# A change to a kernel

A Trainium2 kernel in raw Bass. Each change is traced through the code before it is run; then its result is given, and at the end why.

## The inputs

From the reference program:

~~~python
kernel_name = 'mk_flamingo_gated_d1_seqx_r4_1cbab5'
~~~

The reference program's inputs, by name, type and shape:

~~~text
x: float32 [2, 1024, 256]
ctx_1024: float32 [2, 64, 256]
g_xattn: float32 [1]
g_ffn: float32 [1]
L0_xattn_Wq: float32 [256, 1024]
L0_xattn_Wk: float32 [256, 1024]
L0_xattn_Wv: float32 [256, 1024]
L0_xattn_Wo: float32 [1024, 256]
L0_xattn_bo: float32 [256]
L0_ffn_gate_w: float32 [256, 8]
L0_ffn_w1: float32 [8, 256, 1024]
L0_ffn_b1: float32 [8, 1024]
L0_ffn_w2: float32 [8, 1024, 256]
L0_ffn_b2: float32 [8, 256]
~~~

## The kernel

This version passes the check below. Parts that the changes do not touch are left out, as marked.

~~~python
import concourse.bass as bass
from concourse import mybir
from contextlib import ExitStack
def gated_cross_attention_moe_kernel(nc, x, ctx_tokens, g_xattn, g_ffn, Wq, Wk, Wv, Wo, bo,
                                     gate_w, w1, b1, w2, b2, out):
    f32 = mybir.dt.float32
    f32r = mybir.dt.float32r
    u32 = mybir.dt.uint32
    i32 = mybir.dt.int32
    ALU = mybir.AluOpType
    ACT = mybir.ActivationFunctionType
    AX = mybir.AxisListType.X
    ds = bass.ds
    P = 128
    B, S, D = x.shape
    M = ctx_tokens.shape[1]
    HD = Wq.shape[1]
    DH = 64
    H = HD // DH
    E, _, F = w1.shape
    TOP = 2
    NT = B * S // P
    TB = S // P
    KD = D // P
    NP = HD // P
    NF = F // P
    HM = H * M
    CH = 512
    NCH = S // CH
    BANK = 512
# ... lines 31 to 37 left out
    def place(name, shape, dtype=f32, at=None):
        size = 4
        for n in shape[1:]:
            size *= n
        offset = cursor[0] if at is None else at[0]
        t = nc.alloc_sbuf_tensor_at(name, shape, dtype, offset=offset)
        (cursor if at is None else at)[0] = offset + (size + 31) // 32 * 32
        return t
    xt = place("xt", [P, NT, D])
    yT_hi = place("yT_hi", [P, KD, NT * P], f32r)
    yT_lo = place("yT_lo", [P, KD, NT * P], f32r)
    ident = place("ident", [P, P])
    gate_sb = place("gate_sb", [P, KD, E])
# ... lines 51 to 70 left out
    repb = place("repb", [P, KD, P])
    lg = place("lg", [P, E])
# ... lines 73 to 83 left out
    ones_row = place("ones_row", [1, P])
# ... lines 85 to 90 left out
    warm = place("warm", [1, 2])
    cursor[0] = (cursor[0] + 63) // 64 * 64
    first = [cursor[0]]
    wq_sb = place("wq_sb", [P, KD, HD], at=first)
    wk_sb = place("wk_sb", [P, KD, HD], at=first)
    wv_sb = place("wv_sb", [P, KD, HD], at=first)
    wo_sb = place("wo_sb", [P, NP, D], at=first)
    wqT = place("wqT", [P, NP, D], at=first)
    kT_sb = place("kT_sb", [P, NP, B, M], at=first)
    vT_sb = place("vT_sb", [P, NP, B, M], at=first)
    ctx_sb = place("ctx_sb", [P, D], at=first)
    ctxT = place("ctxT", [P, KD, P], at=first)
    first2 = [cursor[0]]
    stage_w1 = [place("stage_w1_0", [P, KD, F], at=first2)]
    stage_w2 = [place("stage_w2_0", [P, NF, D], at=first2)]
    w1_hi = [place("w1_hi_0", [P, KD, F], f32r, at=first2)]
    w1_lo = [place("w1_lo_0", [P, KD, F], f32r, at=first2)]
    w2_hi = [place("w2_hi_0", [P, NF, D], f32r, at=first2)]
    w2_lo = [place("w2_lo_0", [P, NF, D], f32r, at=first2)]
    first3 = [first2[0]]
    oT = place("oT", [P, KD, S], at=first2)
    yb = place("yb", [P, 2, D], at=first3)
    assert first3[0] <= first2[0]
    second = [max(first[0], first2[0])]
    second2 = [second[0]]
# ... lines 116 to 121 stand in the diff
    pT_lo = place("pT_lo", [P, 2, NP, P], f32r, at=second)
    xT_hi = place("xT_hi", [P, 2, KD, P], f32r, at=second)
    xT_lo = place("xT_lo", [P, 2, KD, P], f32r, at=second)
    xn = place("xn", [P, 2, D], at=second)
    stage_w1.append(place("stage_w1_1", [P, KD, F], at=second2))
    stage_w2.append(place("stage_w2_1", [P, NF, D], at=second2))
    w1_hi.append(place("w1_hi_1", [P, KD, F], f32r, at=second2))
# ... lines 129 to 135 stand in the diff
    def as_f32(ap):
        return ap.bitcast(f32)
    stack = ExitStack()
    with stack:
        ps = stack.enter_context(nc.psum_tensor("ps", [P, 8, BANK], f32))
        def sem(name):
            return stack.enter_context(nc.semaphore(name))
        ld_ctx, ld_wq, ld_wv, ld_wo = (sem("ld_" + n) for n in ("ctx", "wq", "wv", "wo"))
        ld_wk = [sem(f"ld_wk_{i}") for i in range(2)]
        ld_x = [sem(f"ld_x_{i}") for i in range(3)]
        ld_g, ld_bo, ld_gate, ld_b12 = sem("ld_g"), sem("ld_bo"), sem("ld_gate"), sem("ld_b12")
        ident_ready, zeros_ready, rows_ready = sem("ident_ready"), sem("zeros_ready"), sem("rows_ready")
        warm_ready, guess_ready = sem("warm_ready"), sem("guess_ready")
        tanh_done, tg_spread, tg_ready = sem("tanh_done"), sem("tg_spread"), sem("tg_ready")
        grp_done, grp_act, grp_dve = sem("grp_done"), sem("grp_act"), sem("grp_dve")
        grp_hi = sem("grp_hi")
        stats_done, ln_step, pool_step = sem("stats_done"), sem("ln_step"), sem("pool_step")
        ln_ready, xc_ready = sem("ln_ready"), sem("xc_ready")
        xn_ready, xT_done, xhi_ready, xlo_ready = (
            sem(n) for n in ("xn_ready", "xT_done", "xhi_ready", "xlo_ready"))
        scores_done, head_done, max_done, sub_done, exp_done, sum_done, recip_done, mul_done = (
            sem(n) for n in ("scores_done", "head_done", "max_done", "sub_done", "exp_done", "sum_done",
                             "recip_done", "mul_done"))
        pT_done, phi_ready, plo_ready, out_done, x1_done = (
            sem(n) for n in ("pT_done", "phi_ready", "plo_ready", "out_done", "x1_done"))
        y_ready, yT_done, yhi_ready, ylo_ready = (
            sem(n) for n in ("y_ready", "yT_done", "yhi_ready", "ylo_ready"))
        rep_ready, logits_done, idx_ready, gap_ready, gap_done, sel_ready = (
            sem(n) for n in ("rep_ready", "logits_done", "idx_ready", "gap_ready", "gap_done", "sel_ready"))
        y_rstd = sem("y_rstd")
        staged_w1 = [sem("staged_w1_0"), sem("staged_w1_1")]
        staged_w2 = [sem("staged_w2_0"), sem("staged_w2_1")]
        w_hi_done, w_lo_done = sem("w_hi_done"), sem("w_lo_done")
        h_done, gelu_done, hhi_ready, hlo_ready, w2_done = (
# ... lines 170 to 176 stand in the diff
            if q + 1 == NQ:
                return []
            if q > 0:
                return [(c, f)]
            n = c * NF + f
            return [(i // NF, i % NF) for i in range(sum(PIECES[:n]), sum(PIECES[:n + 1]))]
# ... lines 183 to 185 left out
        def sum_is_through(eng, b, c):
            eng.wait_ge(w2_done, ((b * TOP + TOP - 1) * NCH + c + 1) * NF + FREE_SPLITS)
            if b > 0:
                eng.wait_ge(oTT_done, (b - 1) * (TB // 2) + (c + 1) * (TB // 2 // NCH))
# ... lines 190 to 196 left out
        oT0_ready, oT1_ready, oTT_done, x2_done, stored = (
            sem(n) for n in ("oT0_ready", "oT1_ready", "oTT_done", "x2_done", "stored"))
# ... lines 199 to 215 left out
        def a_part(w, i):
            b, half, odd = i // 4, i // 2 % 2, i % 2
# ... lines 218 to 225 left out
        ROUTE0 = 14
        Y_PARTS = [(0, 4), (4, 8), (8, 12), (12, 16)]
        X_PARTS = [(0, TB // 2), (TB // 2, TB), (TB, NT)]
        def run_steps(step):
            for s in STEPS:
                step(s, s % 2)
# ... lines 232 to 238 left out
        def _(sp):
            def load_x(i, t0, t1):
                sp.dma_start(xt[:, t0:t1, :],
                             xf[t0 * P:t1 * P, :].rearrange("(t p) d -> p t d", p=P)).then_inc(ld_x[i], 16)
            sp.dma_start(ctx_sb[:, :], ctx_tokens.rearrange("b m d -> (b m) d")).then_inc(ld_ctx, 16)
            for i in range(2):
                cols = slice(i * HD // 2, (i + 1) * HD // 2)
                sp.dma_start(wk_sb[:, :, cols], Wk.rearrange("(k p) n -> p k n", p=P)[:, :, cols]).then_inc(ld_wk[i], 16)
            load_x(0, 0, TB // 2)
            sp.dma_start(wq_sb[:, :, :], Wq.rearrange("(k p) n -> p k n", p=P)).then_inc(ld_wq, 16)
            sp.dma_start(wv_sb[:, :, :], Wv.rearrange("(k p) n -> p k n", p=P)).then_inc(ld_wv, 16)
            load_x(1, TB // 2, TB)
            sp.dma_start(wo_sb[:, :, :], Wo.rearrange("(k p) n -> p k n", p=P)).then_inc(ld_wo, 16)
            load_x(2, TB, NT)
            sp.dma_start(gate_sb[:, :, :], gate_w.rearrange("(k p) e -> p k e", p=P)).then_inc(ld_gate, 16)
            sp.dma_start(b1T[:, :, :], b1.rearrange("e (f p) -> p e f", p=P), allow_slow_non_contiguous=True).then_inc(ld_b12, 16)
            sp.dma_start(b2T[:, :, :], b2.rearrange("e (k p) -> p e k", p=P), allow_slow_non_contiguous=True).then_inc(ld_b12, 16)
            sp.wait_ge(grp_done, len(groups))
            for q in range(NQ):
                b, slot = q // TOP, q % TOP
                if q < TOP:
                    sp.wait_ge(*((x1_done, 1) if slot == 0 else (out_done, NT)))
                else:
# ... lines 262 to 269 stand in the diff
                sp.wait_ge(x2_done, i + 1)
                sp.dma_start(out[ds(i * 2 * P, 2 * P), :].rearrange("(t p) d -> p t d", p=P),
                             xt[:, ds(i * 2, 2), :]).then_inc(stored, 16)
            sp.wait_ge(stored, 16 * (NT // 2))
        @block.gpsimd
        def _(pool):
# ... lines 276 to 279 left out
            nc.gpsimd.memset(ones_row[:, :], 1.0).then_inc(rows_ready, 1)
            for e in range(E):
                last = nc.gpsimd.memset(iota[:, e:e + 1], float(e))
            last.then_inc(rows_ready, 1)
            pn = [0]
            def link(ins):
                pn[0] += 1
                ins.then_inc(pool_step, 1)
                pool.wait_ge(pool_step, pn[0])
            def newton(t0, t1, rstd, var, guess):
# ... lines 290 to 293 left out
                link(ts(v, var[:, t0:t1], -0.5, None, ALU.mult))
                for _ in range(3):
                    link(tt(u, v, r, ALU.mult))
                    link(tt(u, u, r, ALU.mult))
                    link(ts(u, u, 1.5, None, ALU.add))
                    link(tt(r, u, r, ALU.mult))
            def y_rstds(i):
# ... lines 301 to 307 stand in the diff
                    q = (par - 1) % 2
                    pool.wait_ge(recip_done, t + 1)
                    pr = sx[:, q, :].rearrange("p (h m) -> p h m", m=M)
# ... lines 311 to 313 left out
                if active(t) and t >= 2:
# ... lines 315 to 317 left out
                    tile = xt[:, ds(t, 1), :].rearrange("p o d -> p (o d)")
                    nc.gpsimd.tensor_tensor(xn[:, par, :], tile, mean1[:, ds(t, 1)].broadcast_to([P, D]),
                                            ALU.subtract).then_inc(xc_ready, 1)
                    pool.wait_ge(xc_ready, t - 1)
                    nc.gpsimd.tensor_tensor(xn[:, par, :], xn[:, par, :], rstd1[:, ds(t, 1)].broadcast_to([P, D]),
                                            ALU.mult).then_inc(xn_ready, 1)
                if s == 0:
                    newton(*X_PARTS[1], rstd1, ve_x, 1)
                if s == 4:
# ... lines 327 to 334 stand in the diff
                pool.wait_ge(xc_ready, NT - 2 + t - TB + 1)
                nc.gpsimd.tensor_tensor(yb[:, t % 2, :], yb[:, t % 2, :], rstd2[:, t:t + 1].broadcast_to([P, D]),
                                        ALU.mult).then_inc(y_ready, 1)
        @block.scalar
        def _(act):
# ... lines 340 to 342 left out
            def y_high(t, bank, c0, until):
                act.wait_ge(yT_done, until)
                for k in range(KD):
                    last = nc.scalar.activation(yT_hi[:, k, t * P:(t + 1) * P],
                                                ps[:, bank, c0 + k * P:c0 + (k + 1) * P],
                                                ACT.Copy, accum_out=ysum[:, k, t:t + 1])
                last.then_inc(yhi_ready, 1)
            def route(b):
                act.wait_ge(gap_ready, b + 1)
# ... lines 352 to 358 stand in the diff
                act.wait_ge(staged_w2[0], 16)
                act.wait_ge(sel_ready, 1)
                nc.scalar.activation(w2_hi[0][:, rows, :], stage_w2[0][:, rows, :], ACT.Copy,
                                     scale=swt[:, 0:1]).then_inc(w_hi_done, 1)
            act.wait_ge(rows_ready, 1)
            nc.scalar.activation(warm[:, 0:1], ones_row[:, 0:1], ACT.Exp)
            act.wait_ge(ld_g, 32)
            nc.scalar.activation(tg_row[:, :], gg[:, :], ACT.Tanh).then_inc(tanh_done, 1)
            def group(kind, i):
                n = number[(kind, i)]
                bank = ps[:, GRP_BANK[(kind, i)], :]
# ... lines 370 to 389 left out
            def step(s, par):
                t = s - 2
                if active(t):
                    for half in range(2):
                        act.wait_ge(pT_done, 2 * t + half + 1)
                        if half == 0:
                            wait_pos(act, out_done, t - 1)
                        nc.scalar.activation(pT_hi[:, par, 4 * half:4 * half + 4, :],
                                             ps[:, 4 + half, :].rearrange("p (m i) -> p m i", m=4),
                                             ACT.Copy).then_inc(phi_ready, 1)
                t = s - 1
                if active(t):
                    q = (par - 1) % 2
                    act.wait_ge(sub_done, t + 1)
# ... lines 404 to 408 left out
                if active(t) and t >= 2:
# ... lines 410 to 412 left out
                    nc.scalar.activation(xT_hi[:, q, :, :], ps[:, 7, 0:D].rearrange("p (k i) -> p k i", k=KD),
                                         ACT.Copy).then_inc(xhi_ready, 1)
# ... lines 415 to 426 stand in the diff
                t = s
                if active(t):
                    act.wait_ge(max_done, t + 1)
                    wait_pos(act, pT_done, 2 * (t - 1))
                    for h in range(H // 2, H):
                        c0 = h * M
                        last = nc.scalar.activation(sx[:, par, c0:c0 + M], ps[:, 2 * par + 1, c0 - BANK:c0 - BANK + M],
                                                    ACT.Exp, bias=mx[:, par, h:h + 1],
                                                    accum_out=sm[:, par, h:h + 1])
# ... lines 436 to 443 stand in the diff
                nc.scalar.activation(oT[:, 0, c * CH:(c + 1) * CH], ps[:, 2 * c, :], ACT.Identity,
                                     bias=b2sel[:, b, 0:1]).then_inc(oT0_ready, 1)
            act.sem_inc(gelu_done, FREE_BANKS)
            for q in range(NQ):
                b, slot = q // TOP, q % TOP
                if slot == 0 and b > 0:
                    for c in range(NCH):
                        finish(b - 1, c)
                if slot == TOP - 1 and b + 1 < B:
                    act.wait_ge(sel_ready, b + 2)
                def chunk(c):
                    for f in range(NF):
# ... lines 456 to 470 stand in the diff
                                                 ACT.Copy).then_inc(w_hi_done, 1)
# ... lines 472 to 479 stand in the diff
                over_chunks(act, q, chunk)
            finish(B - 1, 1)
        @block.vector
        def _(dve):
            ln = [0]
            def link(ins):
                ln[0] += 1
                ins.then_inc(ln_step, 1)
                dve.wait_ge(ln_step, ln[0])
            def norm(t0, t1, mean, rstd, var, parts=range(4)):
                tiles, n = slice(t0, t1), t1 - t0
# ... lines 491 to 494 left out
                if 0 in parts:
                    tt(d, me, mo, ALU.subtract)
                    tt(m, me, mo, ALU.add)
                    link(tt(v, ce, co, ALU.add))
                    ts(m, m, 0.5, None, ALU.mult)
                    tt(d, d, d, ALU.mult)
                    link(ts(v, v, 1.0 / D, EPS, ALU.mult, ALU.add))
# ... lines 502 to 516 left out
            def x_norm(i, parts=range(4)):
# ... lines 518 to 521 left out
                if 3 in parts:
                    dve.sem_inc(ln_ready, 1)
                else:
                    dve.sem_inc(guess_ready, 1)
# ... lines 526 to 549 left out
            def x_split(t):
                q = t % 2
                src = ps[:, 7, 0:D].rearrange("p (k i) -> p k i", k=KD)
                dve.wait_ge(xT_done, t + 1)
                nc.vector.tensor_copy(xT_hi[:, q, :, :], src).then_inc(xhi_ready, 1)
                dve.wait_ge(xhi_ready, t + 1)
# ... lines 556 to 561 stand in the diff
            x_tile(0)
            x_tile(1)
            dve.wait_ge(tg_spread, 1)
            nc.vector.tensor_copy(tg[:, :], ps[:, 7, 0:2]).then_inc(tg_ready, 1)
# ... lines 566 to 571 left out
            x_stats(1, range(TB // 2, TB))
            x_norm(1, (0,))
            def step(s, par):
                t = s - LAG
                if active(t):
                    tile = xt[:, ds(t, 1), :].rearrange("p o d -> p (o d)")
                    q = (par + 1) % 2
                    dve.wait_ge(out_done, t + 1)
                    nc.vector.tensor_tensor(tile, ps[:, 6, q * D:(q + 1) * D], tile, ALU.add).then_inc(x1_done, 1)
                    dve.wait_ge(x1_done, t + 1)
# ... lines 582 to 587 stand in the diff
                        dve.wait_ge(phi_ready, 2 * t + half + 1)
                        nc.vector.tensor_tensor(pT_lo[:, par, 4 * half:4 * half + 4, :],
                                                ps[:, 4 + half, :].rearrange("p (m i) -> p m i", m=4),
                                                as_f32(pT_hi[:, par, 4 * half:4 * half + 4, :]),
                                                ALU.subtract).then_inc(plo_ready, 1)
                t = s - 1
                if active(t):
# ... lines 595 to 599 left out
                    dve.wait_ge(head_done, t + 1)
# ... lines 601 to 606 left out
                if active(t) and t >= 2:
                    q = (par + 1) % 2
                    if s in Y_WITH_X:
                        dve.wait_ge(yhi_ready, Y_WITH_X[s] + 1)
                    dve.wait_ge(xhi_ready, t + 1)
                    nc.vector.tensor_tensor(xT_lo[:, q, :, :], ps[:, 7, 0:D].rearrange("p (k i) -> p k i", k=KD),
# ... lines 613 to 620 stand in the diff
                    sc = ps[:, 2 * par:2 * par + 2, :].rearrange("p a (h m) -> p (a h) m", m=M)
                    nc.vector.tensor_reduce(mx[:, par, :], sc, AX, ALU.max, negate=True).then_inc(max_done, 1)
                if s in Y_AFTER:
                    y_low(Y_AFTER[s], 7, D, Y_AFTER[s] + 1)
                t = s
                if active(t):
                    dve.wait_ge(max_done, t + 1)
                    wait_pos(dve, pT_done, 2 * (t - 1))
                    nc.vector.tensor_tensor(sx[:, par, 0:BANK].rearrange("p (h m) -> p h m", m=M),
                                            sc[:, 0:H // 2, :],
                                            mx[:, par, 0:H // 2].unsqueeze(2).broadcast_to([P, H // 2, M]),
                                            ALU.add).then_inc(sub_done, 1)
# ... lines 633 to 635 left out
                    for odd in range(2):
                        group(LATE[s][0], LATE[s][1] + odd)
                if s in (2, 4):
# ... lines 639 to 659 stand in the diff
                norm(t0, t1, mean2, rstd2, ve_y, (0,))
                dve.sem_inc(guess_ready, 1)
            def y_tile(t):
# ... lines 663 to 666 left out
            def y_low(t, bank, c0, until):
                dve.wait_ge(yhi_ready, until)
                nc.vector.tensor_tensor(yT_lo[:, :, t * P:(t + 1) * P],
                                        ps[:, bank, c0:c0 + D].rearrange("p (k i) -> p k i", k=KD),
                                        as_f32(yT_hi[:, :, t * P:(t + 1) * P]), ALU.subtract).then_inc(ylo_ready, 1)
            def route_means(b):
                link(nc.vector.tensor_reduce(rep[:, :], ysum[:, :, b * TB:(b + 1) * TB], AX, ALU.add))
# ... lines 674 to 680 stand in the diff
                dve.wait_ge(idx_ready, b + 1)
                link(nc.vector.tensor_copy(idxf[:, :], idx[:, b, 0:TOP]))
                nc.vector.tensor_tensor(hot[:, :, :], iota[:, :].unsqueeze(1).broadcast_to([P, TOP, E]),
                                        idxf[:, :].unsqueeze(2).broadcast_to([P, TOP, E]), ALU.is_equal)
            def route_shares(b):
                sw = swt[:, b * TOP:(b + 1) * TOP]
# ... lines 687 to 690 left out
                link(nc.vector.tensor_scalar(share[:, 1:2], gap[:, 1:2], -0.5, 0.5, ALU.mult, ALU.add))
                nc.vector.tensor_tensor(b1m[:, :, :, :], b1T[:, :, :].rearrange("p e f -> p f e").unsqueeze(1).broadcast_to([P, TOP, NF, E]),
                                        hot[:, :, :].unsqueeze(2).broadcast_to([P, TOP, NF, E]), ALU.mult)
                link(nc.vector.tensor_scalar(sw, share[:, :], tg[:, 1:2], None, ALU.mult))
                nc.vector.tensor_reduce(b1sel[:, b, :, :], b1m[:, :, :, :], AX, ALU.add)
                nc.vector.tensor_scalar(mix[:, 0, :], hot[:, 0, :], sw[:, 0:1], None, ALU.mult)
                link(nc.vector.tensor_scalar(mix[:, 1, :], hot[:, 1, :], sw[:, 1:2], None, ALU.mult))
                link(nc.vector.tensor_tensor(mix[:, 2, :], mix[:, 0, :], mix[:, 1, :], ALU.add))
                link(nc.vector.tensor_tensor(b2m[:, :, :], b2T[:, :, :].rearrange("p e k -> p k e"),
                                             mix[:, 2, :].unsqueeze(1).broadcast_to([P, KD, E]), ALU.mult))
                link(nc.vector.tensor_reduce(b2sel[:, b, :], b2m[:, :, :], AX, ALU.add))
                dve.sem_inc(sel_ready, 1)
            def w1_low(half):
                cols = slice(half * F // 2, (half + 1) * F // 2)
                dve.wait_ge(w_hi_done, half + 1)
                nc.vector.tensor_tensor(w1_lo[0][:, :, cols], stage_w1[0][:, :, cols],
                                        as_f32(w1_hi[0][:, :, cols]), ALU.subtract).then_inc(w_lo_done, 1)
            def w2_low(half):
                rows = slice(half * NF // 2, (half + 1) * NF // 2)
                dve.wait_ge(w_hi_done, 2 + half + 1)
                nc.vector.scalar_tensor_tensor(w2_lo[0][:, rows, :], stage_w2[0][:, rows, :], swt[:, 0:1],
                                               as_f32(w2_hi[0][:, rows, :]), ALU.mult,
                                               ALU.subtract).then_inc(w_lo_done, 1)
            run_steps(step)
# ... lines 715 to 722 stand in the diff
                if n == LOGITS_AT:
                    route_pick(1)
                if n == SHARES_AT:
                    route_shares(1)
            def second_residual(pair):
                tiles = xt[:, 2 * pair:2 * pair + 2, :]
                dve.wait_ge(oTT_done, pair + 1)
                nc.vector.tensor_tensor(tiles, ps[:, 6 + pair % 2, :].rearrange("p (t d) -> p t d", t=2), tiles,
                                        ALU.add).then_inc(x2_done, 1)
            def finish(b, c):
# ... lines 733 to 739 stand in the diff
                    for c in range(NCH):
                        finish(b - 1, c)
                def chunk(c):
                    for f in range(NF):
                        n = (c + q * NCH) * NF + f
                        dve.wait_ge(gelu_done, n + 1 + FREE_BANKS)
                        dve.wait_ge(w2_done, n + 1)
                        nc.vector.tensor_copy(h_hi[:, f % 4, :], gel[:, f % 2, :]).then_inc(hhi_ready, 1)
                        dve.wait_ge(hhi_ready, n + 1)
                        nc.vector.tensor_tensor(h_lo[:, f % 4, :], gel[:, f % 2, :], as_f32(h_hi[:, f % 4, :]),
                                                ALU.subtract).then_inc(hlo_ready, 1)
                        for pc, pf in pieces(q, c, f):
                            nxt, i = 1 - slot, (pc + q * NCH) * NF + pf
                            dve.wait_ge(w_hi_done, PIECES0 + i * 2 + 1)
                            nc.vector.tensor_tensor(w1_lo[nxt][:, ds(pc, 1), pf * P:(pf + 1) * P],
                                                    stage_w1[nxt][:, ds(pc, 1), pf * P:(pf + 1) * P],
                                                    as_f32(w1_hi[nxt][:, ds(pc, 1), pf * P:(pf + 1) * P]),
                                                    ALU.subtract).then_inc(w_lo_done, 1)
                            dve.wait_ge(w_hi_done, PIECES0 + i * 2 + 2)
                            nc.vector.scalar_tensor_tensor(w2_lo[nxt][:, pf, ds(pc * P, P)],
                                                           stage_w2[nxt][:, pf, ds(pc * P, P)], swt[:, q + 1:q + 2],
                                                           as_f32(w2_hi[nxt][:, pf, ds(pc * P, P)]), ALU.mult,
                                                           ALU.subtract).then_inc(w_lo_done, 1)
# ... lines 763 to 774 left out
        def _(pe):
            mm = nc.tensor.matmul
# ... lines 777 to 780 left out
            def three(acc, hi_w, lo_w, hi_x, lo_x, start, stop):
                mm(acc, hi_w, hi_x, start=start, stop=False)
                mm(acc, hi_w, lo_x, start=False, stop=False)
                return mm(acc, lo_w, hi_x, start=False, stop=stop)
            def group(kind, i):
# ... lines 786 to 789 left out
                if kind == "ctxT":
                    pe.wait_ge(ident_ready, 1)
                    pe.wait_ge(ld_ctx, 16)
                    for k in range(KD):
                        last = nc.tensor.transpose(bank[:, k * P:(k + 1) * P], ctx_sb[:, k * P:(k + 1) * P], ident[:, :])
                if kind in ("kT", "vT"):
# ... lines 796 to 798 left out
                    for m in range(4):
                        for k in range(KD):
                            c0 = (4 * i + m) * P
                            last = mm(bank[:, m * P:(m + 1) * P], w_sb[:, k, c0:c0 + P], ctxT[:, k, :],
                                      start=(k == 0), stop=(k == KD - 1))
                if kind == "wqT":
                    pe.wait_ge(ld_wq, 16)
                    for m in range(2):
                        for k in range(KD):
                            c0 = (2 * i + m) * P
                            last = nc.tensor.transpose(bank[:, (m * KD + k) * P:(m * KD + k + 1) * P],
                                                       wq_sb[:, k, c0:c0 + P], ident[:, :])
                last.then_inc(grp_done, 1)
# ... lines 812 to 818 left out
            def score_pair(i):
                b, half = i // 4, i // 2 % 2
                banks = two_banks("A", i)
                wait_group_read(pe, "kT", half)
                wait_group_read(pe, "wqT", 2 * half + 1)
                for ct in range(KD):
                    for m in range(4):
                        for odd in range(2):
                            r = slice(odd * DH, (odd + 1) * DH)
                            c0 = (ct * 4 + m) * M
                            last = mm(banks[odd][:, c0:c0 + M], wqT[r, 4 * half + m, ct * P:(ct + 1) * P],
                                      kT_sb[r, 4 * half + m, b, :], start=True, stop=True)
                            if ct == KD - 1 and m == 3:
                                last.then_inc(grp_done, 1)
            def value_pair(i):
                b, half = i // 4, i // 2 % 2
                banks = two_banks("VW", i)
                pe.wait_ge(ld_wo, 16)
                wait_group_read(pe, "vT", half)
                for c in range(2):
                    for pos in range(2):
                        m = 4 * half + 2 * c + pos
                        for odd in range(2):
                            r = slice(odd * DH, (odd + 1) * DH)
                            biased = m == 0 and odd == 0
                            last = mm(banks[odd][pos * M:(pos + 1) * M, c * D:(c + 1) * D], vT_sb[r, m, b, :],
                                      wo_sb[r, m, :], start=True, stop=not biased)
                            if c == 1 and pos == 1:
                                last.then_inc(grp_done, 1)
# ... lines 848 to 858 left out
            mm(ps[:, 7, 0:2], ones_row[:, :], tg_row[:, :], start=True, stop=True).then_inc(tg_spread, 1)
# ... lines 860 to 862 left out
            def step(s, par):
                t = s - 2
                if active(t):
# ... lines 866 to 868 left out
                    for half in range(2):
                        wait_pos(pe, plo_ready, 2 * t + half - 1)
                        for m in range(4):
                            c0 = (4 * half + m) * P
# ... lines 873 to 880 stand in the diff
                    q = (par + 1) % 2
                    pe.wait_ge(xn_ready, t + 1)
                    wait_pos(pe, xlo_ready, t)
                    if t == 0:
                        pe.wait_ge(tg_ready, 1)
                    wait_pos(pe, ylo_ready, len([1 for at in (Y_WITH_X, Y_AFTER) for n in at if n < s]))
                    if s in Y_WITH_X:
                        y_transpose(Y_WITH_X[s], 7, D)
                    for k in range(KD):
                        last = nc.tensor.transpose(ps[:, 7, k * P:(k + 1) * P], xn[:, q, k * P:(k + 1) * P], ident[:, :])
                    last.then_inc(xT_done, 1)
# ... lines 892 to 894 left out
                if active(t):
                    if t == 2:
                        wait_group_read(pe, "VW", 3)
                    if t == TB:
                        wait_group_read(pe, "A", 7)
                    if s - 1 in LATE:
                        wait_group_read(pe, LATE[s - 1][0], LATE[s - 1][1] + 1)
# ... lines 902 to 907 stand in the diff
                            wait_group_read(pe, "A", 3 if t == 1 else 2 * c + 1)
                        for k in range(KD):
                            lo, hi = xT_lo[:, par, k, :], xT_hi[:, par, k, :]
                            wh, wl = (w[:, k, ds(boff + c * BANK, BANK)] for w in (a_hi, a_lo))
                            last = three(ps[:, 2 * par + c, :], hi, lo, wh, wl, k == 0, k == KD - 1)
                    last.then_inc(scores_done, 1)
                if s == 0:
# ... lines 915 to 917 left out
                    pe.wait_ge(sub_done, 1)
                    pe.wait_ge(head_done, 1)
                    value_pair(2)
                if s in LATE:
                    pe.wait_ge(sub_done, s)
                    pe.wait_ge(head_done, s)
                    (score_pair if LATE[s][0] == "A" else value_pair)(LATE[s][1])
                if s in Y_AFTER:
                    pe.wait_ge(xlo_ready, s + 2)
# ... lines 927 to 929 left out
                if active(t):
                    if t == TB:
                        wait_group_read(pe, "VW", 7)
                    wait_pos(pe, x1_done, t - 1)
                    bm = (t // TB) * NP
                    acc = ps[:, 6, par * D:(par + 1) * D]
                    for m in range(NP):
                        if m % 4 == 0:
                            pe.wait_ge(plo_ready, 2 * t + m // 4 + 1)
                        vh, vl = (vw[:, ds(bm + m, 1), c * D:(c + 1) * D].rearrange("p o n -> p (o n)") for c in range(2))
                        last = three(acc, pT_hi[:, par, m, :], pT_lo[:, par, m, :], vh, vl, m == 0, m == NP - 1)
                    last.then_inc(out_done, 1)
            def y_transpose(t, bank, c0):
                pe.wait_ge(y_ready, t + 1)
                for k in range(KD):
                    last = nc.tensor.transpose(ps[:, bank, c0 + k * P:c0 + (k + 1) * P],
                                               yb[:, t % 2, k * P:(k + 1) * P], ident[:, :])
                last.then_inc(yT_done, 1)
            def route(b):
                pe.wait_ge(rep_ready, b + 1)
# ... lines 950 to 972 stand in the diff
                    pe.wait_ge(oT0_ready, q // TOP * NCH)
                    pe.wait_ge(oT1_ready, q // TOP * NCH)
                pe.wait_ge(hlo_ready, n + 1 + FREE_GELS)
                for d in range(KD):
                    hi, lo = (w[slot][:, f, d * P:(d + 1) * P] for w in (w2_hi, w2_lo))
                    acc = ps[:, ds(c * KD + d, 1), :].rearrange("p o n -> p (o n)")
                    last = three(acc, hi, lo, h_hi[:, f % 4, :], h_lo[:, f % 4, :],
                                 slot == 0 and f == 0, slot == TOP - 1 and f == NF - 1)
                last.then_inc(w2_done, 1)
            def back(pair):
                c = pair // (CH // P // 2)
# ... lines 984 to 987 left out
                for j in range(2 * KD):
                    t0 = (2 * pair + j // KD) * P % S
                    last = nc.tensor.transpose(ps[:, 6 + pair % 2, j * P:(j + 1) * P],
# ... lines 991 to 1002 stand in the diff
                    route(1)
            for q in range(NQ):
                b, slot = q // TOP, q % TOP
                def chunk(c):
# ... lines 1007 to 1025 stand in the diff
_INS = ["x", "ctx_1024", "g_xattn", "g_ffn", "L0_xattn_Wq", "L0_xattn_Wk", "L0_xattn_Wv", "L0_xattn_Wo",
        "L0_xattn_bo", "L0_ffn_gate_w", "L0_ffn_w1", "L0_ffn_b1", "L0_ffn_w2", "L0_ffn_b2"]
def kernel(**inputs):
# ... lines 1029 to 1044 left out
~~~

## The check

Each version is built for the chip and then run in the instruction-level simulator with its race detector on. The run must end, and the outputs must be finite and agree with the reference within bounds. A version can fail by a data race, a semaphore race, a deadlock, NaN or inf, wrong values, a read of memory that it has not written, or a refusal by the build. The simulator fills memory that was never written with NaN and refuses most reads of bytes that still belong to an earlier tile.

## Change 1, to the kernel above

~~~diff
--- before.py
+++ after.py
@@ -116,6 +116,7 @@
     a_hi = place("a_hi", [P, KD, B * HM], f32r, at=second)
     a_lo = place("a_lo", [P, KD, B * HM], f32r, at=second)
     vw = place("vw", [P, B * NP, 2 * D], f32r, at=second)
+    sx_home = [second[0]]
     sx = place("sx", [P, 2, HM], at=second)
     third = [second[0]]
     pT_hi = place("pT_hi", [P, 2, NP, P], f32r, at=second)
@@ -129,7 +130,7 @@
     w1_lo.append(place("w1_lo_1", [P, KD, F], f32r, at=second2))
     w2_hi.append(place("w2_hi_1", [P, NF, D], f32r, at=second2))
     w2_lo.append(place("w2_lo_1", [P, NF, D], f32r, at=second2))
-    gel = place("gel", [P, 2, CH], at=second2)
+    gel = place("gel", [P, 2, CH], at=sx_home)
     h_hi = place("h_hi", [P, 4, CH], f32r, at=second2)
     h_lo = place("h_lo", [P, 4, CH], f32r, at=third)
     assert second2[0] <= third[0] and third[0] <= second[0]
@@ -170,7 +171,16 @@
             sem(n) for n in ("h_done", "gelu_done", "hhi_ready", "hlo_ready", "w2_done"))
         FREE_BANKS, FREE_GELS, FREE_SPLITS = 2, 2, 4
         PIECES0 = 4
-        MEANS_AT, LOGITS_AT, SHARES_AT = TB, TB + 1, TB + 2
+        Y1_AT = 4
+        MEANS_AT, LOGITS_AT, SHARES_AT = Y1_AT + TB, Y1_AT + TB + 1, Y1_AT + TB + 2
+        LOGITS = [2, 7]
+        EARLY = {NT: (0, 1), NT + 1: (2,)}
+        EARLY_BANK = [2, 3, 7]
+        OWN_BANK = 5
+        def behind(q, c):
+            return 4 if q == 0 and c == 0 else 2
+        def staged(q):
+            return 16 * (q // TOP + 1) + (16 if q % TOP == 0 else 0)
         PIECES = [0, 0, 0, 0, 2, 1, 1, 1, 1, 2, 2, 1, 2, 1, 2, 0]
         assert sum(PIECES) == len(PIECES) == NCH * NF
         def pieces(q, c, f):
@@ -262,8 +272,13 @@
                     sp.wait_ge(w_lo_done, PIECES0 + 2 * NCH * NF * (q - TOP))
                 sp.wait_ge(idx_ready, b + 1)
                 e = sp.value_load(idx[0:1, b, slot:slot + 1], min_val=0, max_val=E - 1)
-                sp.dma_start(stage_w1[slot][:, :, :],
-                             w1[ds(e, 1), :, :].rearrange("o (k p) n -> p (o k) n", p=P)).then_inc(staged_w1[slot], 16)
+                w1_e = w1[ds(e, 1), :, :].rearrange("o (k p) n -> p (o k) n", p=P)
+                if q == 0:
+                    for half in range(2):
+                        cols = slice(half * F // 2, (half + 1) * F // 2)
+                        sp.dma_start(stage_w1[slot][:, :, cols], w1_e[:, :, cols]).then_inc(staged_w1[slot], 16)
+                else:
+                    sp.dma_start(stage_w1[slot][:, :, :], w1_e).then_inc(staged_w1[slot], 32 if slot == 0 else 16)
                 sp.dma_start(stage_w2[slot][:, :, :],
                              w2[ds(e, 1), :, :].rearrange("o (k p) n -> p (o k) n", p=P)).then_inc(staged_w2[slot], 16)
             with sp.Fori(0, NT // 2) as i:
@@ -301,7 +316,7 @@
                 newton(*Y_PARTS[i], rstd2, ve_y, len(X_PARTS) + i)
                 pool.sem_inc(y_rstd, 1)
             def step(s, par):
-                if s in (7, 11, 15):
+                if s in (7, 11):
                     y_rstds((s - 7) // 4)
                 t = s - 1
                 if active(t):
@@ -327,8 +342,8 @@
                     newton(*X_PARTS[2], rstd1, ve_x, 2)
             run_steps(step)
             for t in range(TB, NT):
-                if t == Y_PARTS[3][0]:
-                    y_rstds(3)
+                if t in (Y_PARTS[2][0], Y_PARTS[3][0]):
+                    y_rstds(t // 4)
                 pool.wait_ge(yT_done, t - 1)
                 nc.gpsimd.tensor_tensor(yb[:, t % 2, :], xt[:, t, :], mean2[:, t:t + 1].broadcast_to([P, D]),
                                         ALU.subtract).then_inc(xc_ready, 1)
@@ -352,7 +367,7 @@
                 nc.scalar.activation(gap[:, 1:2], gap[:, 0:1], ACT.Tanh, scale=0.5 / S).then_inc(gap_done, 1)
             def w1_high(half):
                 cols = slice(half * F // 2, (half + 1) * F // 2)
-                act.wait_ge(staged_w1[0], 16)
+                act.wait_ge(staged_w1[0], 16 * (half + 1))
                 nc.scalar.activation(w1_hi[0][:, :, cols], stage_w1[0][:, :, cols], ACT.Copy).then_inc(w_hi_done, 1)
             def w2_high(half):
                 rows = slice(half * NF // 2, (half + 1) * NF // 2)
@@ -415,12 +430,12 @@
                 for y in (Y_WITH_X.get(s), Y_AFTER.get(s)):
                     if y is not None:
                         y_high(y, 7, D, y + 1)
+                if s == NT - 1:
+                    w1_high(0)
                 if s == NT:
                     w1_high(1)
+                    nc.scalar.activation(warm[:, 1:2], ones_row[:, 0:1], ACT.Gelu)
                     w2_high(0)
-                if s == NT + 1:
-                    nc.scalar.activation(warm[:, 1:2], ones_row[:, 0:1], ACT.Gelu)
-                    w2_high(1)
                 if s in LATE:
                     for odd in range(2):
                         group(LATE[s][0], LATE[s][1] + odd)
@@ -436,8 +451,6 @@
                     last.then_inc(head_done, 1)
                 if s == ROUTE0:
                     route(0)
-                if s == NT - 1:
-                    w1_high(0)
             run_steps(step)
             def finish(b, c):
                 sum_is_through(act, b, c)
@@ -456,15 +469,18 @@
                         n = (c + q * NCH) * NF + f
                         act.wait_ge(h_done, n + 1)
                         act.wait_ge(hlo_ready, n + 1)
-                        nc.scalar.activation(gel[:, f % 2, :], ps[:, 4 + f % 2, :], ACT.Gelu,
+                        h_bank = EARLY_BANK[f] if q == 0 and c == 0 and f < 3 else 4 + f % 2
+                        nc.scalar.activation(gel[:, f % 2, :], ps[:, h_bank, :], ACT.Gelu,
                                              bias=b1sel[:, b, slot, f:f + 1]).then_inc(gelu_done, 1)
+                        if q == 0 and n == 2:
+                            w2_high(1)
                         if q == 0 and n == SHARES_AT:
                             route(1)
                         for pc, pf in pieces(q, c, f):
                             nxt = 1 - slot
                             if pf == 0:
                                 act.wait_ge(w2_done, q * NCH * NF + FREE_SPLITS)
-                                act.wait_ge(staged_w1[nxt], ((q + 1) // TOP + 1) * 16)
+                                act.wait_ge(staged_w1[nxt], staged(q + 1))
                                 act.wait_ge(staged_w2[nxt], ((q + 1) // TOP + 1) * 16)
                             nc.scalar.activation(w1_hi[nxt][:, ds(pc, 1), pf * P:(pf + 1) * P],
                                                  stage_w1[nxt][:, ds(pc, 1), pf * P:(pf + 1) * P],
@@ -472,8 +488,8 @@
                             nc.scalar.activation(w2_hi[nxt][:, pf, ds(pc * P, P)], stage_w2[nxt][:, pf, ds(pc * P, P)],
                                                  ACT.Copy, scale=swt[:, q + 1:q + 2]).then_inc(w_hi_done, 1)
                         if q == 0:
-                            if n < TB:
-                                t = TB + n
+                            if 0 <= n - Y1_AT < TB:
+                                t = TB + n - Y1_AT
                                 y_high(t, 6 + t % 2, 0, t + 1)
                         if q == NQ - 1 and (c, f) == FINISH_AT:
                             finish(B - 1, 0)
@@ -556,6 +572,7 @@
                 nc.vector.tensor_tensor(xT_lo[:, q, :, :], src, as_f32(xT_hi[:, q, :, :]),
                                         ALU.subtract).then_inc(xlo_ready, 1)
             nc.vector.memset(warm_w[:, :], 0.0).then_inc(warm_ready, 1)
+            dve.sem_inc(hlo_ready, FREE_GELS)
             group("ctxT", 0)
             x_stats(0, range(0, TB // 2))
             x_norm(0)
@@ -582,6 +599,8 @@
                     nc.vector.bn_stats(stats2[:, ds(t, 1), :].rearrange("p o s -> p (o s)"), tile).then_inc(stats_done, 1)
                     stats_at[0] += 1
                     stats_of[("x1", t)] = stats_at[0]
+                if s == ROUTE0:
+                    route_pick(0)
                 t = s - 2
                 if active(t):
                     for half in range(2):
@@ -613,8 +632,6 @@
                                             as_f32(xT_hi[:, q, :, :]), ALU.subtract).then_inc(xlo_ready, 1)
                 if s in Y_WITH_X:
                     y_low(Y_WITH_X[s], 7, D, Y_WITH_X[s] + 1)
-                if s == ROUTE0:
-                    route_pick(0)
                 t = s
                 if active(t):
                     dve.wait_ge(scores_done, t + 1)
@@ -639,21 +656,21 @@
                     x_stats(2, range(TB + 2 * (s - 2), TB + 2 * (s - 2) + 4))
                     if s == 4:
                         x_norm(2, (0,))
-                if s in (6, 10, 14):
+                if s in (6, 10):
                     y_guess((s - 6) // 4)
                 for y in (Y_WITH_X.get(s + 1), Y_AFTER.get(s + 1)):
                     if y is not None:
                         y_tile(y)
                 if s == ROUTE0 - 1:
                     route_means(0)
-                if s == ROUTE0:
+                if s == NT - 1:
+                    w1_low(0)
+                if s == NT:
                     route_shares(0)
-                if s == NT:
-                    w1_low(0)
+                if s == NT + 1:
+                    y_guess(2)
                     w1_low(1)
-                if s == NT + 1:
                     w2_low(0)
-                    w2_low(1)
             def y_guess(i):
                 t0, t1 = Y_PARTS[i]
                 dve.wait_ge(stats_done, stats_of[("x1", t1 - 1)])
@@ -674,7 +691,7 @@
                 nc.vector.tensor_copy(repb[:, :, :], rep[:, :].unsqueeze(2).broadcast_to([P, KD, P])).then_inc(rep_ready, 1)
             def route_pick(b):
                 dve.wait_ge(logits_done, b + 1)
-                link(nc.vector.tensor_copy(lg[:, :], ps[:, 7, D:D + E]))
+                link(nc.vector.tensor_copy(lg[:, :], ps[:, LOGITS[b], D:D + E]))
                 link(nc.vector.max(top[:, :], lg[:, :]))
                 nc.vector.max_index(idx[:, b, :], top[:, :], lg[:, :]).then_inc(idx_ready, 1)
                 nc.vector.tensor_tensor(gap[:, 0:1], top[:, 0:1], top[:, 1:2], ALU.subtract).then_inc(gap_ready, 1)
@@ -715,8 +732,10 @@
             def along_expert_0(n):
                 if n == 0:
                     y_guess(3)
-                if n < TB:
-                    t = TB + n
+                if n == 2:
+                    w2_low(1)
+                if 0 <= n - Y1_AT < TB:
+                    t = TB + n - Y1_AT
                     y_low(t, 6 + t % 2, 0, t + 1)
                 if n == MEANS_AT:
                     route_means(1)
@@ -733,7 +752,6 @@
                 sum_is_through(dve, b, c)
                 nc.vector.tensor_scalar(oT[:, 1, c * CH:(c + 1) * CH], ps[:, 2 * c + 1, :], b2sel[:, b, 1:2],
                                         None, ALU.add).then_inc(oT1_ready, 1)
-            dve.sem_inc(hlo_ready, FREE_GELS)
             for q in range(NQ):
                 b, slot = q // TOP, q % TOP
                 if slot == 0 and b > 0:
@@ -873,8 +891,14 @@
                             last = nc.tensor.transpose(ps[:, 4 + half, m * P:(m + 1) * P],
                                                        sx[:, par, c0:c0 + P], ident[:, :])
                         last.then_inc(pT_done, 1)
+                if s in EARLY:
+                    pe.wait_ge(sub_done, NT)
+                    pe.wait_ge(head_done, NT)
+                    pe.wait_ge(w_lo_done, 1)
+                    for f in EARLY[s]:
+                        first_layer(0, 0, f)
                 if s == ROUTE0:
-                    pe.wait_ge(xlo_ready, s + 1)
+                    pe.wait_ge(sub_done, s)
                     route(0)
                 t = s + 1
                 if active(t):
@@ -902,6 +926,8 @@
                     pe.wait_ge(xlo_ready, t + 1)
                     wait_pos(pe, sub_done, t - 1)
                     wait_pos(pe, head_done, t - 1)
+                    if t == ROUTE0 + 1:
+                        pe.wait_ge(idx_ready, 1)
                     boff = (t // TB) * HM
                     for c in range(2):
                         if t < 2:
@@ -950,23 +976,23 @@
                 pe.wait_ge(ylo_ready, (b + 1) * TB)
                 pe.wait_ge(ld_gate, 16)
                 for k in range(KD):
-                    last = mm(ps[:, 7, D:D + E], repb[:, k, :], gate_sb[:, k, :], start=(k == 0), stop=(k == KD - 1))
+                    last = mm(ps[:, LOGITS[b], D:D + E], repb[:, k, :], gate_sb[:, k, :], start=(k == 0), stop=(k == KD - 1))
                 last.then_inc(logits_done, 1)
-            run_steps(step)
-            pe.wait_ge(sub_done, NT)
-            pe.wait_ge(head_done, NT)
-            pe.wait_ge(plo_ready, 2 * NT)
-            pe.wait_ge(sel_ready, 1)
-            pe.sem_inc(w2_done, FREE_SPLITS)
             def first_layer(q, c, f):
                 slot, n = q % TOP, (c + q * NCH) * NF + f
                 tok = (c + q // TOP * NCH) * CH
-                pe.wait_ge(gelu_done, n + 1)
+                first = q == 0 and c == 0
+                h_bank = EARLY_BANK[f] if first and f < 3 else 4 + f % 2
+                if not (first and f < OWN_BANK):
+                    pe.wait_ge(gelu_done, n + 1)
                 for k in range(KD):
                     hi, lo = (w[slot][:, k, f * P:(f + 1) * P] for w in (w1_hi, w1_lo))
-                    last = three(ps[:, 4 + f % 2, :], hi, lo, yT_hi[:, k, ds(tok, CH)], yT_lo[:, k, ds(tok, CH)],
+                    last = three(ps[:, h_bank, :], hi, lo, yT_hi[:, k, ds(tok, CH)], yT_lo[:, k, ds(tok, CH)],
                                  k == 0, k == KD - 1)
                 last.then_inc(h_done, 1)
+            run_steps(step)
+            pe.wait_ge(plo_ready, 2 * NT)
+            pe.sem_inc(w2_done, FREE_SPLITS)
             def second_layer(q, c, f):
                 slot, n = q % TOP, (c + q * NCH) * NF + f
                 if f == 0 and q >= TOP:
@@ -991,12 +1017,12 @@
                                                oT[:, j % KD, t0:t0 + P], ident[:, :])
                 last.then_inc(oTT_done, 1)
             def along_expert_0(n):
-                if n < TB:
-                    t = TB + n
-                    if n == 0:
+                if 0 <= n - Y1_AT < TB:
+                    t = TB + n - Y1_AT
+                    if t == TB:
                         pe.wait_ge(x1_done, NT)
-                        pe.wait_ge(xlo_ready, NT)
-                        pe.wait_ge(idx_ready, 1)
+                    if t == TB + 1:
+                        pe.wait_ge(gelu_done, FREE_BANKS + 3)
                     pe.wait_ge(ylo_ready, max(TB, t - 1))
                     y_transpose(t, 6 + t % 2, 0)
                 if n == LOGITS_AT:
@@ -1007,19 +1033,25 @@
                     if q > 0:
                         pe.wait_ge(w_lo_done, q * (2 * NCH * NF) + PIECES0)
                     for f in range(NF):
-                        if q == 0 and c == 0 and f % (NF // 2) == 0:
-                            pe.wait_ge(w_lo_done, f // (NF // 2) + 1)
+                        lag = behind(q, c)
+                        if q == 0 and c == 0:
+                            if f < 3:
+                                continue
+                            if f == NF // 2:
+                                pe.wait_ge(w_lo_done, 2)
                         first_layer(q, c, f)
                         if q == 0:
                             along_expert_0(c * NF + f)
                         if q == NQ - 1 and back_pair(c, f) is not None:
                             back(back_pair(c, f))
-                        if q == 0 and c == 0 and f in (2, NF // 2 + 2):
-                            pe.wait_ge(w_lo_done, 3 if f == 2 else PIECES0)
-                        if f >= 2:
-                            second_layer(q, c, f - 2)
-                    second_layer(q, c, NF - 2)
-                    second_layer(q, c, NF - 1)
+                        if q == 0 and c == 0 and f == lag:
+                            pe.wait_ge(w_lo_done, 3)
+                        if f >= lag:
+                            second_layer(q, c, f - lag)
+                    for f in range(NF - behind(q, c), NF):
+                        if q == 0 and c == 0 and f == NF // 2:
+                            pe.wait_ge(w_lo_done, PIECES0)
+                        second_layer(q, c, f)
                 over_chunks(pe, q, chunk)
             for pair in range(NT // 2 - 2, NT // 2):
                 back(pair)
~~~

### Trace

1. The hunks in order.
 - `gel` moves onto the start of `sx`; `h_hi` therefore slides down in `second2`.
 - New constants: `Y1_AT`, `LOGITS` banks, `EARLY`, `EARLY_BANK`, `OWN_BANK`, `behind`, `staged`.
 - SP: expert 0's w1 load becomes two DMAs, each +16 on `staged_w1[0]`; later slot-0 loads add 32.
 - Pool: `y_rstds(2)` moves from s=15 to t=8 of the tail loop.
 - ACT: `w1_high` waits `16 * (half + 1)`; `w1_high(0)`, the Gelu warm-up and `w2_high(1)` move; gelu reads `h_bank`; `staged(q + 1)`; y tiles start at n=4.
 - DVE: the `hlo_ready` pre-increment goes to the start; `route_pick(0)` moves up; the `w1_low`/`w2_low`/`y_guess(2)` places change; logits come from `LOGITS[b]`.
 - PE: early `first_layer` calls at s=16 and 17, new waits for `route` and the scores, a lag of 4 in the first chunk.

2. Shapes. `pT` runs over 8 blocks, so NP=8, HD=1024, H=16. Row slices `c0 - BANK` with h from 8 give M=64, HM=1024. The listed PIECES has 16 entries and the bank packing gives D=256, KD=2, NF=8, NCH=2, F=1024, S=1024, TB=8, NT=16, B=2.

3. Does `gel` overwrite live `sx`? `gel` is 2·512·4 = 4096 bytes, exactly `sx[:, 0, :]`, used by even tiles. The last is tile 14, transposed by PE at s=16 ahead of the `EARLY` block. ACT's first gelu waits `h_done` 1, raised by a later PE matmul. The Trainium skill's tensor-engine page says matmuls complete in program order, so tile 14's reads are finished. The softmax writers and DVE sums precede `mul_done`. Tile 15 lives in bytes 4096 to 8191. Closed.

4. Does the shifted `h_hi` hit `vw`? Six 8192-byte buffers put `h_hi` at 49152 to 57344 from the region start; `vw` spans 32768 to 65536. The last `vw` reader is the output matmul of tile 15. `h_hi` is written by DVE after its steps, which include `dve.wait_ge(out_done, t + 1)` for t=15. `h_lo` over `pT_hi` closes with the same wait.

5. Early banks. Banks 2 and 3 held tile 15's scores; `sub_done` NT and `head_done` NT are waited at s=16. The same waits cover banks 0 and 1 for `second_layer`. Bank 7 at s=17: `route(0)` waited `ylo_ready` 8, and tile 15's scores waited `xlo_ready` 16, so both halves of bank 7 had been read. Banks 5 and 4 (f=3, 4) follow `plo_ready` 2·NT. For f=5, `gelu_done` 6 less the 2 free means gelu 3 is finished, and that one used bank 5.

6. Bank 7 reuse: tile 9's y transpose at n=5 waits `gelu_done` FREE_BANKS+3 = 5, three gelus, so f=2 is read. Tile 8 uses bank 6 after `x1_done` 16. Closed.

7. Logits in bank 2. At s=14 PE waits `sub_done` 14, so tile 13's max and subtraction have read bank 2. The ACT half reads bank 3 only. DVE copies the logits, linked, before raising `idx_ready`; tile 15's scores at s=15 wait `idx_ready` 1. Can DVE's earlier `route_pick(0)` deadlock? PE at s=14 needs `plo_ready` up to 24 for tile 12's transposes; DVE raised 24 with tile 11 at step 13. `sub_done` 14 and `rep_ready` 1 also come from step 13. No cycle appears.

8. Weight split counts. ACT raises `w_hi_done` as w1 half 0 (s=15), w1 half 1 and w2 half 0 (s=16), w2 half 1 (n=2): 1, 2, 3, 4. DVE consumes in that order and raises `w_lo_done` 1 to 4. PE waits 1 before f=0..2, 2 before f=4, 3 before the first second layer, and 4 before f=4 of the second layer. f=0..3 use columns 0 to 511, the first half. The lag of 4 has four h slots, as `f % 4` supplies: DVE n=4 waits `w2_done` 5, given by `second_layer(0)`, which runs after `first_layer(4)` and needs `hlo_ready` 3. The gelu chain advances: n=2 needs `hlo_ready` 3, the two free plus DVE's n=0.

9. Pool tail: t=8 needs `y_guess(2)` from DVE step 17 and `yT_done` 7, both before PE's tile 8 transpose at n=4. t=12 asks `y_guess(3)`, issued at n=0. Closed.

10. The split w1 load. SP issues, back to back with no wait between,
 `sp.dma_start(stage_w1[slot][:, :, cols], w1_e[:, :, cols]).then_inc(staged_w1[slot], 16)`
 for half 0 and half 1. Both use the same semaphore, `staged_w1[0]`, which goes 0 to 32. ACT's half 0 does `act.wait_ge(staged_w1[0], 16 * (half + 1))`, that is 16. Can 16 be met otherwise than by the first DMA? The skill's DMA page says each participating engine posts its own +1, that completion is not FIFO per issuing engine, and that with two DMAs in flight on one semaphore a wait for the first multiple can pass before that DMA has fully landed. For example twelve engines of the first DMA and four of the second make 16. Being issued from one SP queue does not order them.

11. Is there another wait that stops it? `w1_high(0)` at s=15 has only that wait ahead of the read of `stage_w1[0][:, :, 0:512]`. SP does not wait between the halves. Other split loads avoid the pattern: `ld_wk` and `ld_x` have one semaphore per piece, while `ld_g` is awaited at its full 32. The half 1 wait at 32 is sound, since it is the whole total. So the wait at 16 can be met by different increments.

12. The q=2 count. `staged(2)` = 16·(1+1)+16 = 48, while the semaphore goes from 32 to 64, since that load adds 32. The same DMA page says the excess beyond 16 is added by the sequencer, so 48 does not stand for landed data either. ACT reads `stage_w1[0]` after it at q=1. If the simulator adds 32 at once, this one is harmless; it comes later in any case.

13. Forecast. Memory overlays, banks, counts and cycles close on the printed lines. The open fault is the intermediate wait of 16 on `staged_w1[0]` with two DMAs in flight, present at the first expert load on every schedule and met before the q=2 count. The bytes it guards could also be reported as a data race, but the wait itself is the ambiguous object, so a semaphore race is the expected report.

Verdict before the run: it fails with a semaphore race (chance of passing: 12 in 100).

### Result

The version failed with a semaphore race.

~~~text
SemaphoreRace: Activation (I-925) waits for semaphore $158 staged_w1_0 >= 16, which can be met by SP (I-160) (incremented it to 16) and also by SP (I-165) (incremented it to 32): on hardware the wait may pass after either.
~~~

## Trying a fix

Steps 10 and 11 found this: Activation I-925 is `w1_high(0)` waiting for `staged_w1_0` >= 16, while SP I-160 and I-165 are the two half loads. Each half needs its own semaphore. Step 12's count of 48 inside a 32 increment needs mending too.

~~~diff
--- before.py
+++ after.py
@@ -166,4 +166,5 @@
         y_rstd = sem("y_rstd")
         staged_w1 = [sem("staged_w1_0"), sem("staged_w1_1")]
+        staged_half = [sem("staged_half_0"), staged_w1[0]]
         staged_w2 = [sem("staged_w2_0"), sem("staged_w2_1")]
         w_hi_done, w_lo_done = sem("w_hi_done"), sem("w_lo_done")
@@ -181,5 +182,5 @@
             return 4 if q == 0 and c == 0 else 2
         def staged(q):
-            return 16 * (q // TOP + 1) + (16 if q % TOP == 0 else 0)
+            return 16 * (q // TOP + 1)
         PIECES = [0, 0, 0, 0, 2, 1, 1, 1, 1, 2, 2, 1, 2, 1, 2, 0]
         assert sum(PIECES) == len(PIECES) == NCH * NF
@@ -277,7 +278,7 @@
                     for half in range(2):
                         cols = slice(half * F // 2, (half + 1) * F // 2)
-                        sp.dma_start(stage_w1[slot][:, :, cols], w1_e[:, :, cols]).then_inc(staged_w1[slot], 16)
+                        sp.dma_start(stage_w1[slot][:, :, cols], w1_e[:, :, cols]).then_inc(staged_half[half], 16)
                 else:
-                    sp.dma_start(stage_w1[slot][:, :, :], w1_e).then_inc(staged_w1[slot], 32 if slot == 0 else 16)
+                    sp.dma_start(stage_w1[slot][:, :, :], w1_e).then_inc(staged_w1[slot], 16)
                 sp.dma_start(stage_w2[slot][:, :, :],
                              w2[ds(e, 1), :, :].rearrange("o (k p) n -> p (o k) n", p=P)).then_inc(staged_w2[slot], 16)
@@ -368,5 +369,5 @@
             def w1_high(half):
                 cols = slice(half * F // 2, (half + 1) * F // 2)
-                act.wait_ge(staged_w1[0], 16 * (half + 1))
+                act.wait_ge(staged_half[half], 16)
                 nc.scalar.activation(w1_hi[0][:, :, cols], stage_w1[0][:, :, cols], ACT.Copy).then_inc(w_hi_done, 1)
             def w2_high(half):
~~~

Each first half load now has a semaphore that no other DMA in flight raises. Slot 0 counts 16 for half 1 and 32 for q = 2, whose load waits for the split to finish. One semaphore is added, which should fit in the 256 on the core, of which some are reserved. The main risk is a second fault in the moved banks, overlays or waits that the early report hid; the trace found those closed. Chance of passing: 82 in 100.

The patched version passed the check.

The pass confirms that one semaphore per half removes the reported race; the patched version was not run on a chip. It cures the fault, adds no order beyond each half's own landing, and keeps the split load and the early start on half 0. It costs one semaphore. The change of the `q` = 2 count from 48 to 32 was not tested alone. In the patched version no printed wait takes part of the total of DMAs that are in flight together on one semaphore.

## Why change 1 failed

The rule is in the Trainium skill's DMA page: with two DMAs in flight on one semaphore, a wait for the first 16 can pass before the first DMA has landed, because the engines of the second also add to the count. Before the change each slot-0 load was one DMA, awaited at 16 and then at 32, and the second was issued only after the first had been split. On a chip ACT could split stale weights (not run).

The trace in hindsight. Step 10 decided it, and step 11 holds too: nothing else stood ahead of the read. The second fault, which step 12 called harmless if the simulator adds 32 at once, was never reported, so no run shows it alone. By the DMA page the excess 16 could lift 32 to 48 on a chip before data landed (not run). In the patched version `staged(2)` is 32, the full total of half 1 and the later load. Step 9 rests partly on the left-out first lines of `newton`. The other closures fit the pass, since the patch changes only these semaphores and their counts.

To carry over. When one load is split into several DMAs so that a consumer can start on the first piece, check that a piece awaited separately while another may be in flight has its own semaphore; where pieces in flight together share one, only their full total proves that the data landed. DMAs may share a semaphore where the later one is issued only after the wait for the earlier one has passed, as half 1 and the `q` = 2 load do in the patch.
